# A change to a kernel

A Trainium2 kernel in raw Bass. Each change is traced through the code before it is run; then its result is given, and at the end why.

## The inputs

From the reference program:

~~~python
kernel_name = 'mk_macaron_d1_jaxref_r4_83dea8'
~~~

The reference program's inputs, by name, type and shape:

~~~text
L0_attn_x: float32 [4, 512, 512]
L0_attn_qkv_w: float32 [16, 48]
L0_attn_conv_w0: float32 [8, 1, 3, 3]
L0_attn_conv_b0: float32 [8]
L0_attn_conv_w1: float32 [8, 1, 3, 3]
L0_attn_conv_b1: float32 [8]
L0_attn_proj_w: float32 [16, 16]
L0_attn_proj_b: float32 [16]
L0_attn_ln_w: float32 [16]
L0_attn_ln_b: float32 [16]
L0_ffn_w12: float32 [8, 512, 512]
L0_ffn_w3: float32 [8, 512, 256]
L0_ffn_router_w: float32 [8, 512]
L0_ffn_expert_bias: float32 [8]
L0_ffn_sw1: float32 [2048, 512]
L0_ffn_sw2: float32 [2048, 512]
L0_ffn_sw3: float32 [512, 2048]
~~~

## The kernel

This version passes the check below. Parts that the changes do not touch are left out, as marked.

~~~python
from contextlib import ExitStack
import concourse.bass as bass
from concourse import mybir
ALU = mybir.AluOpType
ACT = mybir.ActivationFunctionType
AX = mybir.AxisListType
F32 = mybir.dt.float32
BF16 = mybir.dt.bfloat16
I32 = mybir.dt.int32
P = 128
EPS = 1e-5
class Count:
    def __init__(self, sem):
        self.sem = sem
        self.n = 0
class Own:
    def __init__(self, eng, count):
        self.eng, self.c, self.k = eng, count, 0
# ... lines 19 to 28 left out
def macaron(nc, x, wall, rwT, ebias, qkvw, projw, projb, convw, convb, lnw, lnb, out):
    ROWS, D = x.shape
    NDC = D // P
    E = rwT.shape[1]
    NU = (wall.shape[0] - 1) // 2
    WW = wall.shape[2]
    HC = 256
    KT = HC // P
    NT = ROWS // P
    IMG = 512
    TI = IMG // P
    IMAGES = ROWS // IMG
    NB = (2 * ROWS + E * (P - 1)) // P
    C = qkvw.shape[0]
    H = C // 2
    WL = 8
    NTOK = WL * WL
    PL = NTOK * H
    HALVES = 2 * IMAGES
    AP1 = NTOK * C
    SCALE = float(H) ** -0.5
    GU = 2 * NDC * HC
    W3OFF = GU
    PASSES = ((0, 0), (0, 1), (1, 0))
# ... lines 53 to 59 stand in the diff
    xln2 = nc.dram_tensor("xln2", [ROWS, D], F32).ap()
    attd = nc.dram_tensor("attd", [ROWS, D], F32).ap()
    x2d = nc.dram_tensor("x2d", [ROWS, D], F32).ap()
# ... lines 63 to 68 stand in the diff
        def sb(name, shape, dt=F32):
            return ctx.enter_context(nc.sbuf_tensor(name, shape, dt))
        banks = [ctx.enter_context(nc.psum_tensor(f"bank{i}", [P, 512], F32)) for i in range(8)]
        psG, psU, psD, psS = banks[0], banks[1], banks[2:6], banks[6:8]
        wr = sb("wr", [P, E, 2, WW], BF16)
        wb = sb("wb", [P, 2, 2, WW], BF16)
        xT = [sb(f"xT{i}", [P, 2, NDC, IMG], BF16) for i in range(2)]
        hs = sb("hs", [P, 2, 2, IMG], BF16)
        sgh = sb("sgh", [P, 2, IMG])
        rows = sb("rows", [P, 9, D])
        R_TOK, R_TMP, R_QKV = 2 * AP1, 3 * AP1, 4 * AP1
        R_SMALL = R_QKV + 2 * 6 * PL
        region = sb("region", [P, R_SMALL + 3 * NTOK])
        WIDE = 2 * AP1
# ... lines 83 to 108 left out
        scores = sb("scores", [P, NT, E])
# ... lines 110 to 113 left out
        def S(name):
            if name not in sems:
                sems[name] = Count(ctx.enter_context(nc.semaphore(name)))
            return sems[name]
        own = {n: S(f"own_{n}") for n in ("dve", "pool")}
        class Stage:
            def __init__(self, **adds):
                self.base = {n: S(n).n for n in adds}
                self.adds = adds
            def at(self, name, k):
                return self.base[name] + k
            def end(self):
                for n, k in self.adds.items():
                    S(n).n += k
        def words(at, n, dt=F32):
            a = region[:, at:at + n]
            return a if dt == F32 else a.bitcast(dt)
        def T(q):
            return rows[:, q, :]
        def wide(at):
            return words(at, WIDE, BF16).rearrange("p (a c r) -> p a c r", a=2, c=NDC)
# ... lines 135 to 139 left out
        in_block = smalls[:, 1344:1656].bitcast(BF16).rearrange("p (t k) -> p t k", t=NT)
# ... lines 141 to 147 stand in the diff
        def image_of(u):
            return u // IMAGES, u % IMAGES
        XT = [xT[0], xT[1], wide(0), wide(WIDE), xT[0], xT[1], xT[0], wide(0)]
# ... lines 151 to 153 left out
        def chunk(s):
            return order_of(s // UNIT)[s % UNIT // KT]
        raw = [words(R_QKV + q * WW, WW) for q in range(2)]
# ... lines 157 to 218 stand in the diff
        def load_gu(e, s):
            u, m = s // UNIT, s % UNIT // KT + 2
            w = order_of(u)[m]
            if u == 1:
                e.wait_ge(S(f"split_stored{w % 2}").sem, 16 * NU // 2)
            e.wait_ge(S("h_u").sem, s + 1)
            e.dma_start(wb[:, w % 2, :, 0:GU], wsplit[w, :, :, 0:GU]).then_inc(S(f"gu_loaded{w % 2}").sem, 16)
        def load_down(e, s):
            u, m = s // UNIT, s % UNIT // KT + 2
            w = order_of(u)[m]
            e.wait_ge(S("h_d").sem, 4 * (s + 1))
            e.dma_start(wb[:, w % 2, :, GU:WW], wsplit[w, :, :, GU:WW]).then_inc(S(f"down_loaded{w % 2}").sem, 16)
# ... lines 231 to 239 left out
        class Prep:
            def __init__(self, n):
                self.n, self.f, self.i, self.tt = n, n // NT, n % NT // TI, n % TI
                self.j = n - NT
                self.q = n % 2
                self.xr = T(4 + self.q) if self.f else T(n % 4)
                self.xc = T(6 + self.q)
                self.xT32 = T(8)
                self.to = XT[IMAGES * self.f + self.i]
                self.cols = slice(self.tt * P, (self.tt + 1) * P)
            def sp_load(self, e):
                n = self.n
                if not self.f:
                    if n >= 4:
                        e.wait_ge(S("p_xc").sem, n - 3)
                    e.dma_start(self.xr, x[row_of(n), :]).then_inc(S(f"x_loaded{n % 4}").sem, 16)
                    return
                if self.tt == 0:
                    e.wait_ge(S("t_stored").sem, HALF_MOVES * (2 * self.i + 2))
                if self.j >= 2:
                    e.wait_ge(S(f"p_x2st{self.q}").sem, 16 * (self.j // 2))
                e.wait_ge(S("p_xc").sem, n - 1)
                e.dma_start(self.xr, x1d[row_of(n), :]).then_inc(S(f"p_rows{self.q}").sem, 16)
                e.wait_ge(S("side_made").sem, piece("rows", n - 2))
                e.wait_ge(S(f"p_kept{self.q}").sem, kept(n - 2))
                e.dma_start(self.xc, attd[row_of(n), :]).then_inc(S(f"p_rows{self.q}").sem, 16)
            def sp_store(self, e):
                if self.f:
                    e.wait_ge(S("p_x2").sem, self.j + 1)
                    e.dma_start(x2d[row_of(self.n), :], self.xr).then_inc(S(f"p_x2st{self.q}").sem, 16)
                e.wait_ge(S("p_xc").sem, self.n + 1)
                e.dma_start(xnd[row_of(self.n), :], self.xc).then_inc(S(f"p_kept{self.q}").sem, 16)
# ... lines 272 to 299 left out
                    e.wait_ge(S("h_u").sem, UNIT * (self.i + 2 + 1))
# ... lines 301 to 303 left out
            def vec_low(self, e):
                e.wait_ge(S("side_read").sem, piece("rows", self.n))
                e.tensor_tensor(self.to[:, 1, :, self.cols], self.xT32.rearrange("p (c r) -> p c r", c=NDC),
                                self.to[:, 0, :, self.cols], ALU.subtract).then_inc(S("p_lo").sem, 1)
            def pe_logits(self, e, ps):
                e.wait_ge(S("side_read").sem, piece("rows", self.n))
# ... lines 310 to 313 left out
            def act_logits(self, e, ps):
                e.activation(scores[:, self.n % NT, :], ps[:, 0:E], ACT.Copy).then_inc(S("side_read").sem, 1)
# ... lines 316 to 321 left out
            e.tensor_scalar(mv[:, q, 1:2], mv[:, q, 1:2], EPS, None, ALU.add).then_inc(S(name).sem, 1)
# ... lines 323 to 385 stand in the diff
            for k in range(max(0, m - WAYS), m):
                e.wait_ge(S(f"c_out{k % WAYS}").sem, stored_value(k))
# ... lines 388 to 407 stand in the diff
                    for k in range(NB - 2, NB):
# ... lines 409 to 414 left out
            def sp_load(self, e):
# ... lines 416 to 421 stand in the diff
                    e.wait_ge(S("c_ln").sem, self.m + 1)
                    e.dma_start(xln2[self.rows, :], self.a).then_inc(S(f"c_out{self.q}").sem, 16)
            def vec_sum(self, e, o):
                n = self.m // WAYS + 1
                e.wait_ge(S(f"c_y{self.q}").sem, 32 * n)
                e.wait_ge(S(f"c_x{self.q}").sem, 16 * n)
                o.do(e.scalar_tensor_tensor(out=self.a, in0=self.a, scalar=coef[:, self.f, 0, self.t:self.t + 1], in1=self.r,
                                            op0=ALU.mult, op1=ALU.add))
                o.sync()
                e.scalar_tensor_tensor(out=self.r, in0=self.b, scalar=coef[:, self.f, 1, self.t:self.t + 1], in1=self.a,
                                       op0=ALU.mult, op1=ALU.add).then_inc(S("c_sum").sem, 1)
                if self.ln:
                    e.wait_ge(S("c_sum").sem, self.m + 1)
                    row_stats(e, o, self.r, 2 + self.m % 2, "c_var")
# ... lines 436 to 446 left out
        CHOSEN, WEIGHTS, PLACED = 19, 6, 41
        def advance(routing, n):
            for _ in range(n):
                next(routing)
# ... lines 451 to 487 left out
        def route(e, o, f):
            at = 0
# ... lines 490 to 599 left out
                e.dma_start(bias3[q:q + 1, :], bpart[q][0:1, :]).then_inc(S("bias_moved").sem, 16)
        def attention_constants(e, o):
            w4 = projf.rearrange("p (t c) -> p t c", t=8)
            full = [P, 8, C]
# ... lines 604 to 626 left out
            src = brow
            for q in range(3):
# ... lines 629 to 631 left out
                if q < 2:
# ... lines 633 to 635 left out
                    src = brest
# ... lines 637 to 649 stand in the diff
            loaded = None if n < 4 else TILE[n - 4][NORMED] + 1
            TILE.append((loaded, at, at + 1, (at + 2, 0), (at + 2, 3 if n < 4 else 4)))
# ... lines 652 to 679 stand in the diff
        def pieces_at(s, pos):
            return [(k, p[2:]) for k, p in enumerate(PIECES) if p[:2] == (s, pos)]
        def piece(kind, n, m=0):
            return PIECE_NO[kind, n, m] + 1
        def pieces_before(s):
            return sum(p[0] < s for p in PIECES)
        def lows_at(s, early):
            return [n for n, t in enumerate(TILE) if t[ROWS][0] == s and (t[ROWS][1] == 0) == early]
# ... lines 688 to 705 stand in the diff
        def works_at(h, s):
            return [w for w in WORKS if WORK_SLOT[h][w] == s]
        class Half:
            def __init__(self, h):
                self.h, self.b = h, h // 2
                q = h % 2
                at = R_QKV + q * 6 * PL
                self.qkv = words(at, 6 * PL)
                self.plane = [words(at + k * PL, PL) for k in range(6)]
                self.V, self.Q, self.K = ([self.plane[k] for k in pair] for pair in ((0, 5), (1, 3), (2, 4)))
                self.sco = words(q * AP1, AP1)
                self.s = [self.sco[:, r * PL:(r + 1) * PL] for r in range(2)]
                self.tok, self.tmp = words(R_TOK, AP1), words(R_TMP, AP1)
                self.inv = [words(R_SMALL + r * NTOK, NTOK) for r in range(2)]
                self.var = words(R_SMALL + 2 * NTOK, NTOK)
                self.sq, self.dl, self.back = (self.qkv[:, k * AP1:(k + 1) * AP1] for k in range(3))
                image = slice(self.b * IMG, (self.b + 1) * IMG)
                s0 = 8 * q
                self.img = xln2[image, :].rearrange("r c -> (r c)").rearrange(
                    "(s i g e) -> s g i e", s=16, i=WL, g=16)[s0:s0 + 8]
                self.res = attd[image, :].rearrange("r c -> (r c)").rearrange(
                    "(c s i e) -> i c s e", c=C, s=16, i=WL)[:, :, s0:s0 + 8, :]
            def sp_load(self, e):
                h = self.h
                if h < 2:
# ... lines 731 to 740 stand in the diff
            def sp_reload(self, e):
                e.wait_ge(S("side_made").sem, piece("qkv", min(self.h + 1, HALVES - 1), WL - 1))
# ... lines 743 to 745 left out
            def sp_store(self, e):
                e.wait_ge(S("side_read").sem, piece("out", self.h, 1))
                for i in range(WL):
                    e.dma_start(self.res[i], self.back[16 * i:16 * i + 16, :].rearrange("p (s e) -> p s e", s=8)
                                ).then_inc(S("t_stored").sem, 16)
# ... lines 751 to 757 left out
            def act_turn(self, e, m, ps):
                if m == 0:
# ... lines 760 to 766 stand in the diff
                e.matmul(ps[:, 0:3 * P], self.tok[:, g * P:(g + 1) * P], wqkv[:],
                         start=True, stop=True).then_inc(S("side_made").sem, 1)
            def act_qkv(self, e, g, ps):
# ... lines 770 to 772 left out
                first = self.qkv[:, 0:3 * PL].rearrange("p (a m) -> p a m", a=3)
# ... lines 774 to 777 left out
                e.activation(third[:, :, :, g], ps[:, 5 * n:6 * n].rearrange("p (j c) -> p j c", j=WL),
                             ACT.Copy).then_inc(S("side_read").sem, 1)
            def products(self, e, o, few, many):
                t = self.tmp.rearrange("p (w a b c) -> p w a b c", w=2, a=WL, b=WL)
                full = [P, 2, WL, WL, H]
# ... lines 783 to 785 left out
            def vec_work(self, e, o, kind, r, k):
                h = self.h
                two = slice(k * 2 * P // 2, (k + 1) * 2 * P // 2)
                if kind == "scores":
# ... lines 790 to 796 stand in the diff
                    o.do(e.tensor_reduce(self.s[r][:, two], self.tmp.rearrange("p (n c) -> p n c", c=H), AX.X, ALU.add))
                elif kind == "max":
# ... lines 799 to 802 left out
                    e.tensor_tensor(s3, s3, self.inv[r][:, :, None].to_broadcast([P, NTOK, WL]),
                                    ALU.subtract).then_inc(S("t_s").sem, 1)
# ... lines 805 to 861 left out
                    e.wait_ge(S("bias_moved").sem, 48)
# ... lines 863 to 869 left out
            def act_proj(self, e, k, ps):
                two = ps[:].rearrange("p (t s c) -> p t s c", s=2, c=C)
                cols = slice(k * 2 * P, (k + 1) * 2 * P)
# ... lines 873 to 904 left out
                mm.then_inc(S("side_made").sem, 1)
# ... lines 906 to 923 stand in the diff
            at[0] += n
            assert at[0] <= R_SMALL
# ... lines 926 to 935 left out
        with nc.Block() as blk:
            @blk.sync
# ... lines 938 to 950 stand in the diff
                        ev.sp_store_ln(e)
                    for c in combines(s):
                        c.sp_store(e)
# ... lines 954 to 956 left out
                    for p in preps(s, NORMED):
                        p.sp_store(e)
                    if s == UNIT:
# ... lines 960 to 981 stand in the diff
                    for m in range(WAYS):
                        Combine(NT * f + m).sp_load(e)
                for s in range(START, SLOTS_ALL):
# ... lines 985 to 993 stand in the diff
                e.wait_ge(S("router_loaded").sem, 16)
                e.wait_ge(S("ident_ready").sem, 1)
                def products(ps, s, gu, name, between):
                    w, k, xt = chunk(s), s % 2, XT_READ[s // UNIT]
                    i = 0
                    for c in range(NDC):
                        if c == NDC // 2:
                            sides(s, between)
                        for wp, xp in PASSES:
                            at = gu * NDC * HC + c * HC + k * P
                            m = e.matmul(ps[:], wb[:, w % 2, wp, at:at + P], xt[:, xp, c, :],
                                         start=(i == 0), stop=(i == 3 * NDC - 1))
                            i += 1
# ... lines 1007 to 1015 stand in the diff
                        at = W3OFF + k * D
                        m = e.matmul(psD[tt][:], hs[:, s % 2, hp, tt * P:(tt + 1) * P], wb[:, w % 2, wp, at:at + D],
                                     start=(first and i == 0), stop=(last and i == 2))
                    m.then_inc(S("h_d").sem, 1)
                def down_ready(s):
                    e.wait_ge(S("h_lo").sem, s + 1)
                    if s % 2 == 0:
                        if s < UNIT:
                            e.wait_ge(S("w_low").sem, split_done("down", chunk(s)))
# ... lines 1025 to 1061 left out
                            e.wait_ge(S("x_moved").sem, 16 * (u - 1))
                    if s % 2 == 0:
                        if s < UNIT:
                            e.wait_ge(S("w_low").sem, split_done("gu", chunk(s)))
# ... lines 1066 to 1092 left out
                def routed(f):
# ... lines 1094 to 1128 left out
                    def down_of(k):
# ... lines 1130 to 1133 left out
                        for kt in range(KT):
                            for wp, hp in PASSES:
                                at = W3OFF + kt * D
# ... lines 1137 to 1140 left out
                    e.wait_ge(S("p_slot").sem, f + 1)
# ... lines 1142 to 1148 stand in the diff
                            rows_T(k + 1)
# ... lines 1150 to 1161 left out
            def _(e):
                def load(dst, src):
                    e.dma_start(dst, src).then_inc(c_in.sem, 16)
# ... lines 1165 to 1206 left out
                def slot(s):
# ... lines 1208 to 1218 left out
                    if s >= 0:
                        e.wait_ge(S("h_mul").sem, s + 1)
                        if s >= 2:
                            e.wait_ge(S("h_d").sem, 4 * (s - 1))
                        e.activation(hs[:, s % 2, 0, :], sgh[:, s % 2, :], ACT.Copy).then_inc(S("h_hi").sem, 1)
                        if reload_after(s):
                            load_gu(e, s)
# ... lines 1226 to 1235 stand in the diff
                            Half(h).act_root(e)
# ... lines 1237 to 1240 left out
                    for f in range(2):
                        if s == SIGMOID_SLOT[f]:
                            e.wait_ge(S("side_read").sem, piece("logits", NT * (f + 1) - 1))
                            e.activation(scores[:], scores[:], ACT.Sigmoid).then_inc(S("p_sc").sem, 1)
                def routed(f):
                    def rows_hi(k):
# ... lines 1247 to 1249 left out
                        e.activation(xsT[k % 2][:, 0, :], psX[:], ACT.Copy).then_inc(S("r_hi").sem, 1)
# ... lines 1251 to 1304 left out
                        e.wait_ge(S("w_low").sem, len(SPLITS))
# ... lines 1306 to 1347 left out
            def _(e):
                o = Own(e, own["dve"])
                e.wait_ge(S("ident_ready").sem, 1)
                routing = [None, None]
                def slot(s):
# ... lines 1353 to 1356 left out
                        e.wait_ge(S("h_u").sem, s + 1)
# ... lines 1358 to 1379 left out
                    for f in range(2):
                        k = s - ROUTE_SLOT[f]
                        if k == 0:
# ... lines 1383 to 1397 stand in the diff
                            Half(h).vec_spread(e, o)
                    for h in range(HALVES):
                        for kind, r, k in works_at(h, s):
                            Half(h).vec_work(e, o, kind, r, k)
                    for h in range(HALVES):
# ... lines 1403 to 1409 stand in the diff
                                        ALU.subtract).then_inc(S("r_lo").sem, 1)
                    def hidden(k):
# ... lines 1412 to 1414 left out
                        e.tensor_tensor(hf[k % 2], psH[k % 2][:, HC:2 * HC], sg[k % 2], ALU.mult).then_inc(
                            S("r_mul").sem, 1)
                        e.wait_ge(S("r_hbh").sem, NB * f + k + 1)
                        e.tensor_tensor(hb[k % 2][:, 1, :], hf[k % 2], hb[k % 2][:, 0, :],
                                        ALU.subtract).then_inc(S("r_hbl").sem, 1)
# ... lines 1420 to 1432 left out
                for s in range(START, SLOTS_ALL):
# ... lines 1434 to 1440 stand in the diff
    import numpy as np
# ... lines 1442 to 1444 left out
    B, R, D = L0_attn_x.shape
    E = L0_ffn_w12.shape[0]
    NU = L0_ffn_sw1.shape[0] // 256
# ... lines 1448 to 1476 left out
~~~

## The check

Each version is built for the chip and then run in the instruction-level simulator with its race detector on. The run must end, and the outputs must be finite and agree with the reference within bounds. A version can fail by a data race, a semaphore race, a deadlock, NaN or inf, wrong values, a read of memory that it has not written, or a refusal by the build. The simulator fills memory that was never written with NaN and refuses most reads of bytes that still belong to an earlier tile.

## Change 1, to the kernel above

~~~diff
--- before.py
+++ after.py
@@ -53,7 +53,7 @@
     UNIT = NU * KT
     UNITS = 2 * IMAGES
     SLOTS_ALL = UNITS * UNIT
-    ROUTED_AT = (2 * UNIT, 7 * UNIT)
+    ROUTED_AT = (UNIT + 8, 7 * UNIT + 4)
     assert W3OFF + KT * D == WW and NB == 39 and UNIT == 16 and NU == E and NT == 16
     x1p = nc.dram_tensor("x1p", [ROWS, D], F32).ap()
     x1d = nc.dram_tensor("x1d", [ROWS, D], F32).ap()
@@ -63,6 +63,7 @@
     x2p = nc.dram_tensor("x2p", [ROWS, D], F32).ap()
     xnd = nc.dram_tensor("xnd", [ROWS, D], F32).ap()
     sorted_y = nc.dram_tensor("sorted_y", [NB * P, D], F32).ap()
+    xT3d = nc.dram_tensor("xT3d", [P, 2, NDC, IMG], BF16).ap()
     wsplit = nc.dram_tensor("wsplit", [NU, P, 2, WW], BF16).ap()
     ctx = ExitStack()
     with ctx:
@@ -141,7 +142,7 @@
         named = smalls[:, 1664:2288].bitcast(BF16).rearrange("p (t k) -> p t k", t=NT)
         lists = smalls[:, 2288:2444].rearrange("p (h k) -> p h k", h=2)
         blocks, row = smalls[:, 2444:2460], smalls[:, 2460:2476]
-        SCRATCH = wr[:, E - 2].rearrange("p a w -> p (a w)").bitcast(F32)
+        SCRATCH = wr[:, E - 1].rearrange("p a w -> p (a w)").bitcast(F32)
         projf, pbf, cbcol, mean8, bprod, brow, brest = (SCRATCH[:, a:a + n] for a, n in (
             (0, P), (P, P), (2 * P, 1), (2 * P + 8, 8), (3 * P, P), (D, 4 * P), (2 * D, 4 * P)))
         bpart = [SCRATCH[:, (3 + q) * D:(3 + q) * D + 2 * P].bitcast(BF16) for q in range(3)]
@@ -157,62 +158,65 @@
         SPLITS = []
         for w in range(NU):
             SPLITS += [(2 * w - 2, "gu", w), (2 * w - 1, "down", w)]
-        SPLITS += [(UNIT + 2 * ex, "expert", ex) for ex in range(E)]
+        for ex in range(E):
+            at = 2 * ex + 4 if ex < E - 1 else UNIT + 3
+            SPLITS += [(at, "gu", NU + ex), (at + 1, "down", NU + ex)]
+        SPLITS.sort(key=lambda p: p[0])
         SPLIT_NO = {(kind, n): k for k, (_, kind, n) in enumerate(SPLITS)}
         def splits_at(s):
             return [(kind, n) for at, kind, n in SPLITS if at == s]
         def split_part(kind, n):
-            if kind == "expert":
-                return wr[:, n], slice(0, WW)
-            return wb[:, n % 2], slice(0, GU) if kind == "gu" else slice(GU, WW)
+            cols = slice(0, GU) if kind == "gu" else slice(GU, WW)
+            return (wr[:, n - NU] if n >= NU else wb[:, n % 2]), cols
+        def raw_of(n):
+            if NU <= n < NU + E - 2:
+                return wr[:, n - NU + 1].rearrange("p a w -> p (a w)").bitcast(F32)
+            return raw[n % 2]
         def raw_wait(e, kind, n):
-            q = n % 2
-            if kind == "expert":
-                e.wait_ge(S(f"raw_gu_loaded{q}").sem, 16 * (NU // 2 + n // 2 + 1))
-                e.wait_ge(S(f"raw_down_loaded{q}").sem, 16 * (NU // 2 + n // 2 + 1))
+            if n >= NU:
+                e.wait_ge(S(f"expert_loaded{n - NU}").sem, 16)
             elif kind == "gu":
-                e.wait_ge(S(f"raw_gu_loaded{q}").sem, 16 * (n // 2 + 1))
+                e.wait_ge(S(f"raw_gu_loaded{n % 2}").sem, 16 * (n // 2 + 1))
             else:
-                e.wait_ge(S(f"raw_down_loaded{q}").sem, 16 * (n // 2 + 1))
+                e.wait_ge(S(f"raw_down_loaded{n % 2}").sem, 16 * (n // 2 + 1))
         def act_split(e, kind, n):
             dst, cols = split_part(kind, n)
             raw_wait(e, kind, n)
-            if kind == "gu" and n >= 2:
+            if kind == "gu" and 2 <= n < NU:
                 e.wait_ge(S("h_u").sem, 2 * n - 2)
                 e.wait_ge(S(f"split_stored{n % 2}").sem, 16 * (n // 2))
-            if kind == "down" and n >= 2:
+            if kind == "down" and 2 <= n < NU:
                 e.wait_ge(S("h_d").sem, 4 * (2 * n - 2))
-            e.activation(dst[:, 0, cols], raw[n % 2][:, cols], ACT.Copy).then_inc(S("w_high").sem, 1)
+            if kind == "gu" and NU < n < NU + E - 1:
+                e.wait_ge(S("w_low").sem, split_done("down", n - 1))
+            if kind == "gu" and n == NU + E - 1:
+                e.wait_ge(S("bias_moved").sem, 48)
+            e.activation(dst[:, 0, cols], raw_of(n)[:, cols], ACT.Copy).then_inc(S("w_high").sem, 1)
         def vec_split(e, kind, n):
             dst, cols = split_part(kind, n)
             e.wait_ge(S("w_high").sem, SPLIT_NO[kind, n] + 1)
-            e.tensor_tensor(dst[:, 1, cols], raw[n % 2][:, cols], dst[:, 0, cols], ALU.subtract).then_inc(S("w_low").sem, 1)
+            e.tensor_tensor(dst[:, 1, cols], raw_of(n)[:, cols], dst[:, 0, cols], ALU.subtract).then_inc(S("w_low").sem, 1)
         def split_done(kind, n):
             return SPLIT_NO[kind, n] + 1
-        def load_raw(e, kind, n):
+        def load_raw(e, n):
             q = n % 2
-            if kind == "expert":
-                last = ("down", NU - 2 + q) if n < 2 else ("expert", n - 2)
-                row = 2 * n + 1
-            else:
-                last = ("down", n - 2)
-                row = 2 * n
-            if kind == "expert" or n >= 2:
-                e.wait_ge(S("w_low").sem, split_done(*last))
-            src = wall[row:row + 1].rearrange("o p w -> (o p) w")
+            src = wall[2 * n if n < NU else 2 * (n - NU) + 1].rearrange("p w -> p w")
+            if 2 <= n < NU or n >= NU + E - 2:
+                e.wait_ge(S("w_low").sem, split_done("down", n - 2 if n < NU else n - E))
+            if n >= NU:
+                e.dma_start(raw_of(n), src).then_inc(S(f"expert_loaded{n - NU}").sem, 16)
+                return
             e.dma_start(raw[q][:, 0:GU], src[:, 0:GU]).then_inc(S(f"raw_gu_loaded{q}").sem, 16)
             e.dma_start(raw[q][:, GU:WW], src[:, GU:WW]).then_inc(S(f"raw_down_loaded{q}").sem, 16)
         def store_split(e, w):
             e.wait_ge(S("w_low").sem, split_done("down", w))
             e.dma_start(wsplit[w], wb[:, w % 2]).then_inc(S(f"split_stored{w % 2}").sem, 16)
         def raws_at(s):
-            if 0 <= s < UNIT and s % 2 == 0:
-                w = s // 2 + 2
-                return [("shared", w)] if w < NU else [("expert", w - NU)]
-            if UNIT <= s < 2 * UNIT - 2 and s % 2 == 1:
-                n = (s - UNIT) // 2 + 2
-                return [("expert", n)] if n < E else []
-            return []
+            if s % 2 == 0 and 0 <= s < 2 * (NU - 2):
+                return [s // 2 + 2]
+            if s % 2 == 1 and 0 < s < 2 * (E - 2):
+                return [NU + s // 2]
+            return [NU + E - 2] if s == 2 * NU - 4 else [NU + E - 1] if s == 2 * NU - 2 else []
         def chunk_loaded(u, m):
             w = order_of(u)[m]
             return w % 2, 16 * (3 * (u - 1) + (m - 2) // 2 + 1)
@@ -323,63 +327,73 @@
         def pool_root(e, q, var, root, n):
             e.wait_ge(S(var).sem, n + 1)
             e.tensor_tensor(rstd[:, q, :], mv[:, q, 1:2], nhalf[:], ALU.pow).then_inc(S(root).sem, 1)
-        EV_STORED = [16, 32, 64, 96, 112, 128, 144, 160]
+        EVACS = [(UNIT, 0, x, x1p, False), (ROUTED_AT[0], 1, x, x1p, False), (2 * UNIT, 1, x1p, x1d, True),
+                 (3 * UNIT, 2, x1p, x1d, True), (4 * UNIT, 3, x1p, x1d, True), (5 * UNIT, 0, x2d, x2p, False),
+                 (6 * UNIT, 1, x2d, x2p, False), (7 * UNIT, 2, x2d, x2p, False), (ROUTED_AT[1], 3, x2d, x2p, False),
+                 (8 * UNIT, 3, None, out, False)]
+        EV_AT = [ev[0] for ev in EVACS]
+        EV_STORED = [16 * (v + 1 + sum(ev[4] for ev in EVACS[:v + 1])) for v in range(len(EVACS))]
+        EV_LOAD = [at - 5 for at in EV_AT]
+        EV_LOAD[1], EV_LOAD[2], EV_LOAD[8] = EV_AT[1] - 4, EV_AT[2] - 2, EV_AT[8] - 3
+        LAST = len(EVACS) - 1
         class Evac:
-            def __init__(self, u):
-                self.u = u
-                self.f, self.i = image_of(u)
-                self.ln = self.f == 0 and self.i >= 2
-                if self.f == 0:
-                    self.src, self.dst = (x, x1p) if self.i < 2 else (x1p, x1d)
-                else:
-                    self.src, self.dst = (x2d, x2p) if self.i < 3 else (x2p, out)
+            def __init__(self, v):
+                self.v = v
+                self.end, self.i, self.src, self.dst, self.ln = EVACS[v]
+                self.k = sum(ev[4] for ev in EVACS[:v])
+            def tile(self, tt):
+                return T((5, 8, 2, 6)[tt] if self.v == LAST else tt)
             def rows(self, tt):
                 return slice(self.i * IMG + tt * P, self.i * IMG + (tt + 1) * P)
             def sp_load(self, e):
-                u = self.u
-                if u == 0:
+                v = self.v
+                if v == 0:
                     e.wait_ge(S("p_xc").sem, NT)
-                elif u == 2 or u == 7:
-                    combined(e, NT if u == 2 else 2 * NT)
+                elif v in (2, 3):
+                    combined(e, NT // 2 * (v - 1))
                 else:
-                    evacuated(e, u - 1)
+                    evacuated(e, v - 1)
                 for tt in range(TI):
                     e.dma_start(T(tt), self.src[self.rows(tt), :]).then_inc(S(f"ev_x{tt}").sem, 16)
             def vec_sum(self, e, o):
-                u = self.u
+                v = self.v
                 for tt in range(TI):
-                    e.wait_ge(S(f"ev_x{tt}").sem, 16 * (u + 1))
-                    e.wait_ge(S("h_d").sem, 4 * (UNIT * (u + 1) - 1) + tt + 1)
-                    e.scalar_tensor_tensor(out=T(tt), in0=psD[tt][:], scalar=0.5, in1=T(tt), op0=ALU.mult,
+                    t = self.tile(tt)
+                    if v == LAST:
+                        e.wait_ge(S("c_sum").sem, 2 * NT - TI + tt + 1)
+                    else:
+                        e.wait_ge(S(f"ev_x{tt}").sem, 16 * (v + 1))
+                    e.wait_ge(S("h_d").sem, 4 * (self.end - 1) + tt + 1)
+                    e.scalar_tensor_tensor(out=t, in0=psD[tt][:], scalar=0.5, in1=t, op0=ALU.mult,
                                            op1=ALU.add).then_inc(S("ev").sem, 1)
                 if self.ln:
                     for tt in range(TI):
-                        e.wait_ge(S("ev").sem, 4 * u + tt + 1)
+                        e.wait_ge(S("ev").sem, 4 * v + tt + 1)
                         row_stats(e, o, T(tt), 4 + tt, "ev_var")
             def pool_rstd(self, e):
                 for tt in range(TI):
-                    pool_root(e, 4 + tt, "ev_var", "ev_rstd", 4 * (self.i - 2) + tt)
+                    pool_root(e, 4 + tt, "ev_var", "ev_rstd", 4 * self.k + tt)
             def vec_norm(self, e):
                 for tt in range(TI):
-                    e.wait_ge(S("ev_rstd").sem, 4 * (self.i - 2) + tt + 1)
-                    e.wait_ge(S(f"ev_stored{tt}").sem, EV_STORED[self.u] - 16)
+                    e.wait_ge(S("ev_rstd").sem, 4 * self.k + tt + 1)
+                    e.wait_ge(S(f"ev_stored{tt}").sem, EV_STORED[self.v] - 16)
                     e.tensor_scalar(T(tt), T(tt), mv[:, 4 + tt, 0:1], rstd[:, 4 + tt, :], ALU.subtract,
                                     ALU.mult).then_inc(S("ev_ln").sem, 1)
             def sp_store(self, e):
                 for tt in range(TI):
-                    e.wait_ge(S("ev").sem, 4 * self.u + tt + 1)
-                    e.dma_start(self.dst[self.rows(tt), :], T(tt)).then_inc(S(f"ev_stored{tt}").sem, 16)
+                    e.wait_ge(S("ev").sem, 4 * self.v + tt + 1)
+                    e.dma_start(self.dst[self.rows(tt), :], self.tile(tt)).then_inc(S(f"ev_stored{tt}").sem, 16)
             def sp_store_ln(self, e):
                 for tt in range(TI):
-                    e.wait_ge(S("ev_ln").sem, 4 * (self.i - 2) + tt + 1)
+                    e.wait_ge(S("ev_ln").sem, 4 * self.k + tt + 1)
                     e.dma_start(xln2[self.rows(tt), :], T(tt)).then_inc(S(f"ev_stored{tt}").sem, 16)
-        def evacuated(e, u):
+        def evacuated(e, v):
             for tt in range(TI):
-                e.wait_ge(S(f"ev_stored{tt}").sem, EV_STORED[u])
+                e.wait_ge(S(f"ev_stored{tt}").sem, EV_STORED[v])
         WAYS = 3
-        COMBINE_ORDER = [list(range(NT)), list(range(12, NT)) + list(range(12))]
+        KEPT = 2 * NT - TI
         def combine_stores(m):
-            return 2 if m < 8 else 1
+            return 2 if m < TI else 1 if m < KEPT else 0
         def stored_value(m):
             return 16 * sum(combine_stores(k) for k in range(m % WAYS, m + 1, WAYS))
         def combined(e, m):
@@ -388,20 +402,26 @@
         class Combine:
             def __init__(self, m):
                 self.m, self.f, self.q = m, m // NT, m % WAYS
-                self.t = COMBINE_ORDER[self.f][m % NT]
+                self.t = m % NT
                 self.i = self.t // TI
-                self.ln = m < 8
+                self.ln = m < TI
                 self.a, self.b, self.r = (T(3 * self.q + k) for k in range(3))
+                if m == 2 * NT - 1:
+                    self.r = T(6)
                 if self.f == 0:
-                    self.src, self.dst = (x1p, x1d) if self.i < 2 else (x, x1p)
+                    self.src, self.dst = ((x1p, x1d), (x1p, x1p), (x, x1p), (x, x1p))[self.i]
                 else:
-                    self.src, self.dst = (x2p, out) if self.i < 3 else (x2d, x2p)
+                    self.src, self.dst = (x2p, out)
                 self.rows = slice(self.t * P, (self.t + 1) * P)
             def free(self, e):
                 if self.m % NT < WAYS:
-                    evacuated(e, 6 if self.f else 1)
+                    evacuated(e, 8 if self.f else 1)
                     e.wait_ge(S("p_slot").sem, self.f + 1)
+                elif self.m == 2 * NT - 1:
+                    e.wait_ge(S("c_sum").sem, 2 * NT - 2)
                 else:
+                    if self.f == 0 and 8 <= self.m < 8 + WAYS:
+                        evacuated(e, 2)
                     e.wait_ge(S(f"c_out{self.q}").sem, stored_value(self.m - WAYS))
             def pool_gather(self, e):
                 if self.m % NT == 0:
@@ -416,6 +436,8 @@
                 self.free(e)
                 e.dma_start(self.r, self.src[self.rows, :]).then_inc(S(f"c_x{self.q}").sem, 16)
             def sp_store(self, e):
+                if self.m >= KEPT:
+                    return
                 e.wait_ge(S("c_sum").sem, self.m + 1)
                 e.dma_start(self.dst[self.rows, :], self.r).then_inc(S(f"c_out{self.q}").sem, 16)
                 if self.ln:
@@ -637,13 +659,13 @@
             e.engine_nop().then_inc(S("bias_parts").sem, 1)
             yield
         HALF_MOVES = 16 * 8
-        BIAS_SLOT, BIAS_STEPS = UNIT + 3, (3, 3, 2, 2, 2, 2, 2, 2)
+        BIAS_SLOT, BIAS_STEPS = UNIT - 2, (5, 5, 4, 4)
         CONST_SLOT = 2
         LOADED, STATS, NORMED, ROWS, LOGITS = range(5)
-        D_SLOT = [ROUTED_AT[0] + 4 + 15 * h // 2 for h in range(HALVES)]
+        D_SLOT = [ROUTED_AT[0] + 5 + 35 * h // 4 for h in range(HALVES)]
         B_SLOT = D_SLOT[1:] + [D_SLOT[-1] + 8]
-        NORM_SLOT = [b + 2 for b in B_SLOT[:-1]] + [B_SLOT[-1] + 1]
-        OUT_AT = [((n + 1, 0), (n + 1, 2)) for n in NORM_SLOT]
+        NORM_SLOT = [b + 2 for b in B_SLOT[:-1]] + [B_SLOT[-1] + 2]
+        OUT_AT = [((n + 1, 4), (n + 1, 5)) for n in NORM_SLOT]
         TILE = []
         for n in range(NT):
             at = n - 7 if n < 4 else n - 4
@@ -652,28 +674,28 @@
         for i in range(IMAGES):
             ready = OUT_AT[2 * i + 1][1][0] + 1
             if i < IMAGES - 1:
-                for at in (ready + 1, ready + 2, ready + 4, ready + 5):
-                    TILE.append((max(at - 1, ready) if at > ready + 2 else ready, at, at + 1, (at + 2, 0), (at + 2, 4)))
+                for k, at in enumerate((ready + 1, ready + 2, ready + 4, ready + 5)):
+                    TILE.append((at - 1 if k else ready, at, at + 1, (at + 2, 0), (at + 2, 4)))
             else:
-                for at in (ready, ready + 1):
-                    TILE.append((at, at, at, (at + 1, 0), (at + 1, 1)))
-                    TILE.append((at, at, at, (at + 1, 2), (at + 1, 4)))
+                for at in (ready + 1, ready + 2):
+                    TILE.append((at - 1, at, at, (at + 1, 1), (at + 1, 2)))
+                    TILE.append((at - 1, at, at, (at + 1, 3), (at + 1, 5)))
         START = TILE[0][STATS]
-        SIGMOID_SLOT = [TILE[NT * f + NT - 1][LOGITS][0] + (f == 0) for f in range(2)]
+        SIGMOID_SLOT = [TILE[NT * f + NT - 1][LOGITS][0] for f in range(2)]
         ROUTE_SLOT = [s + 1 for s in SIGMOID_SLOT]
-        LIST_SLOT = [s + 3 for s in ROUTE_SLOT]
-        assert LIST_SLOT[1] + 3 < ROUTED_AT[1]
+        LIST_SLOT = [s + 4 for s in ROUTE_SLOT]
+        assert all(LIST_SLOT[f] + 3 < ROUTED_AT[f] for f in range(2))
         PIECES = [t[ROWS] + ("rows", n, 0) for n, t in enumerate(TILE)]
         PIECES += [t[LOGITS] + ("logits", n, 0) for n, t in enumerate(TILE)]
-        PIECES += [(ROUTE_SLOT[f] + 1, 1 if f else 3, "ranks", f, 0) for f in range(2)]
-        PIECES += [(LIST_SLOT[f] + 1 + k, 1, "list", f, k) for f in range(2) for k in range(2)]
+        PIECES += [(ROUTE_SLOT[f] + 1, 3, "ranks", f, 0) for f in range(2)]
+        PIECES += [(LIST_SLOT[f] + 1 + k, 4, "list", f, k) for f in range(2) for k in range(2)]
         PIECES += [(BIAS_SLOT - 1, 5, "bias", 0, 0)]
         for h in range(HALVES):
             d, b, end = D_SLOT[h], B_SLOT[h], h == HALVES - 1
             PIECES += [(d - 2, m, "turn", h, m) for m in range(2)]
             PIECES += [(d - 2, 2 + g, "qkv", h, g) if g < 4 else (d - 1, g - 4, "qkv", h, g) for g in range(WL)]
-            PIECES += [(b, m if end else 3 + 2 * m, "back", h, m) for m in range(2)]
-            PIECES += [(b, 2 + k, "proj", h, k) if end else (b + 1, (0, 1, 3, 4)[k], "proj", h, k) for k in range(4)]
+            PIECES += [(b, 4 + m, "back", h, m) for m in range(2)]
+            PIECES += [(b + 1, (0, 1, 3, 4)[k], "proj", h, k) for k in range(4)]
             PIECES += [OUT_AT[h][m] + ("out", h, m) for m in range(2)]
         PIECES.sort(key=lambda p: p[:2])
         PIECE_NO = {p[2:]: k for k, p in enumerate(PIECES)}
@@ -688,18 +710,29 @@
         WORKS = [("scores", 0, x) for x in range(4)] + [("max", 0, 0)] + [("scores", 1, x) for x in range(4)] + [
             ("max", 1, 0), ("sums", 0, 0)] + [("values", 0, x) for x in range(4)] + [("sums", 1, 0)] + [
             ("values", 1, x) for x in range(4)] + [("merge", 0, 0)]
-        SHARE = {"scores": 2.5, "values": 2.5, "max": 1.5, "sums": 1.2, "merge": 2.8}
-        NORM_SHARE = 5.0
+        SHARE = {"scores": 2.5, "values": 2.6, "max": 1.5, "sums": 1.3, "merge": 2.8}
+        PE_SHARE = {"rows": 0.7, "logits": 0.6, "turn": 0.7, "qkv": 0.65, "back": 0.7, "proj": 1.2, "out": 0.7}
+        def spare(h, s):
+            left = 7.5 - 0.8 + sum(PE_SHARE.get(p[2], 1.0) for p in PIECES if p[0] == s)
+            left -= sum(2.2 * (t[STATS] == s) + 0.6 * (t[NORMED] == s) + 0.7 * (t[ROWS][0] == s) for t in TILE)
+            left -= 5.5 * (s in NORM_SLOT) + 2.8 * (s in EV_AT)
+            left -= sum((1.5 + 2.0 * (m < TI)) * (at == s) for m, at in enumerate(COMBINE_SLOT))
+            return max(left, 0.5)
+        COMBINE_SLOT = [ROUTED_AT[0] + 2 * (m // 3) + m % 3 // 2 for m in range(8)]
+        COMBINE_SLOT += [2 * UNIT + 3 + 2 * (m // 3) + m % 3 // 2 for m in range(8)]
+        COMBINE_SLOT += [ROUTED_AT[1] + 2 * (m // 3) + m % 3 // 2 for m in range(NT)]
         WORK_SLOT = []
-        for d, b in zip(D_SLOT, B_SLOT):
-            full = (sum(SHARE[w[0]] for w in WORKS) + NORM_SHARE) / (b - d)
-            at, used = d, 0.0
+        for h, (d, b) in enumerate(zip(D_SLOT, B_SLOT)):
+            left = [spare(h, s) for s in range(d, b)]
+            rate = sum(left) / sum(SHARE[w[0]] for w in WORKS)
+            at, room, done = d, left[0], 0.0
             WORK_SLOT.append({})
             for w in WORKS:
-                if used + SHARE[w[0]] / 2 > full and at < b - 1:
-                    at, used = at + 1, used - full
-                    used += NORM_SHARE if at == d + 2 else 0
-                used += SHARE[w[0]]
+                cost = SHARE[w[0]] * rate
+                while done + cost / 2 > room and at < b - 1:
+                    at += 1
+                    room += left[at - d]
+                done += cost
                 WORK_SLOT[-1][w] = at
         EXP_SLOT = [[at["max", r, 0] + 1 for r in range(2)] for at in WORK_SLOT]
         CONV_SLOT = EXP_SLOT
@@ -731,10 +764,10 @@
                     e.wait_ge(S("x_moved").sem, 16)
                 else:
                     e.wait_ge(S("side_made").sem, piece("out", h - 2, 1))
-                if h < 4:
+                if h < 2:
                     combined(e, 2 * h + 2)
                 else:
-                    evacuated(e, self.b)
+                    evacuated(e, self.b + 1)
                 for s in range(8):
                     e.dma_start(self.sco[16 * s:16 * s + 16, :].rearrange("p (i e) -> p i e", i=WL),
                                 self.img[s]).then_inc(S("t_x").sem, 16)
@@ -760,7 +793,7 @@
                     if self.h >= 2:
                         e.wait_ge(S("t_out").sem, self.h - 1)
                     elif self.h == 0:
-                        e.wait_ge(S("x_moved").sem, 32)
+                        e.wait_ge(S("x3_kept").sem, 16)
                 e.activation(self.tok[:, m * 512:(m + 1) * 512], ps[:], ACT.Copy).then_inc(S("side_read").sem, 1)
             def pe_qkv(self, e, g, ps):
                 e.wait_ge(S("side_read").sem, piece("turn", self.h, g // 4))
@@ -790,7 +823,7 @@
                     if r == 0 and k == 0:
                         e.wait_ge(S("side_read").sem, piece("qkv", h, WL - 1))
                         if h == 0:
-                            e.wait_ge(S("x_moved").sem, 32)
+                            e.wait_ge(S("x3_kept").sem, 16)
                     q = self.Q[r][:, two].rearrange("p (w a c) -> p w a c", w=2, a=WL)[:, :, :, None, :]
                     kk = self.K[r][:, two].rearrange("p (w b c) -> p w b c", w=2, b=WL)[:, :, None, :, :]
                     self.products(e, o, q, kk)
@@ -906,18 +939,14 @@
             def act_out(self, e, m, ps):
                 dst = self.back.rearrange("p (g j) -> p j g", j=WL)[:, 4 * m:4 * m + 4, :]
                 e.activation(dst, ps[:].rearrange("p (j g) -> p j g", j=4), ACT.Copy).then_inc(S("side_read").sem, 1)
-        COMBINE_SLOT = []
-        for base in ROUTED_AT:
-            COMBINE_SLOT += [base + 2 * (m // 3) + (m % 3) // 2 for m in range(NT)]
         def preps(s, stage):
             return [Prep(n) for n in range(2 * NT) if TILE[n][stage] == s]
         def combines(s):
             return [Combine(m) for m in range(2 * NT) if COMBINE_SLOT[m] == s]
         def evac_after(s):
-            return [Evac(s // UNIT - 1)] if s > 0 and s % UNIT == 0 and s not in ROUTED_AT else []
+            return [Evac(v) for v, at in enumerate(EV_AT) if at == s and s not in ROUTED_AT]
         def evac_ln_at(s):
-            u = s // UNIT - 1
-            return [Evac(u)] if s % UNIT == 1 and u in (2, 3) else []
+            return [Evac(v) for v, at in enumerate(EV_AT) if at + 1 == s and EVACS[v][4]]
         at = [R_QKV]
         def take(n, dt=F32):
             a = words(at[0], n, dt)
@@ -938,13 +967,14 @@
             def _(e):
                 for n in range(4):
                     Prep(n).sp_load(e)
-                load_raw(e, "shared", 0)
-                load_raw(e, "shared", 1)
+                load_raw(e, 0)
+                load_raw(e, 1)
                 def slot(s):
                     for p in preps(s, LOADED):
                         p.sp_load(e)
-                    if s >= 0 and s % UNIT == 11:
-                        Evac(s // UNIT).sp_load(e)
+                    for v in range(LAST):
+                        if s == EV_LOAD[v]:
+                            Evac(v).sp_load(e)
                     for ev in evac_after(s):
                         ev.sp_store(e)
                     for ev in evac_ln_at(s):
@@ -960,22 +990,24 @@
                         e.wait_ge(S("p_lo").sem, NT)
                         e.wait_ge(S("h_u").sem, UNIT)
                         e.dma_start(xT[0][:], wide(0)).then_inc(S("x_moved").sem, 16)
+                        e.dma_start(xT3d, wide(WIDE)).then_inc(S("x3_kept").sem, 16)
+                    if s == 2 * UNIT + 1:
+                        e.wait_ge(S("x3_kept").sem, 16)
+                        e.wait_ge(S("h_u").sem, 2 * UNIT)
+                        e.dma_start(xT[1][:], xT3d).then_inc(S("x_moved").sem, 16)
                     if 0 <= s < UNIT and s % 2 == 0:
                         store_split(e, s // 2)
-                    for kind, n in raws_at(s):
-                        load_raw(e, kind, n)
+                    for n in raws_at(s):
+                        load_raw(e, n)
                     for h in range(HALVES):
-                        if s == D_SLOT[h] - 3:
+                        if s == D_SLOT[h] - (3 if h < 1 else 4):
                             Half(h).sp_load(e)
                         if s == B_SLOT[h]:
                             Half(h).sp_reload(e)
                         if s == OUT_AT[h][1][0]:
                             Half(h).sp_store(e)
                 def routed(f):
-                    Evac(6 if f else 1).sp_store(e)
-                    if f == 0:
-                        e.wait_ge(S("h_u").sem, 2 * UNIT)
-                        e.dma_start(xT[1][:], wide(WIDE)).then_inc(S("x_moved").sem, 16)
+                    Evac(8 if f else 1).sp_store(e)
                     for k in range(NB):
                         e.wait_ge(S("r_yo").sem, NB * f + k + 1)
                         e.dma_start(sorted_y[k * P:(k + 1) * P, :], yo[k % 2]).then_inc(S(f"y_stored{k % 2}").sem, 16)
@@ -985,9 +1017,9 @@
                     if s in ROUTED_AT:
                         routed(ROUTED_AT.index(s))
                     slot(s)
-                Evac(UNITS - 1).sp_store(e)
-                evacuated(e, UNITS - 1)
-                combined(e, 2 * NT)
+                Evac(LAST).sp_store(e)
+                evacuated(e, LAST)
+                combined(e, KEPT)
             @blk.tensor
             def _(e):
                 expert = {}
@@ -1007,9 +1039,9 @@
                     m.then_inc(S(name).sem, 1)
                 def down(s, tt):
                     w, k = chunk(s), s % 2
-                    first, last = s % UNIT == 0, s % UNIT == UNIT - 1
+                    first, last = s == 0 or s in EV_AT, s + 1 in EV_AT
                     if first and s:
-                        e.wait_ge(S("ev").sem, 4 * (s // UNIT - 1) + tt + 1)
+                        e.wait_ge(S("ev").sem, 4 * EV_AT.index(s) + tt + 1)
                     if s in ROUTED_AT and tt >= 2:
                         e.wait_ge(S("r_yo").sem, NB * (ROUTED_AT.index(s) + 1))
                     for i, (wp, hp) in enumerate(PASSES):
@@ -1142,7 +1174,7 @@
                     e.wait_ge(S("w_low").sem, len(SPLITS))
                     e.wait_ge(S("side_read").sem, pieces_before(ROUTED_AT[f]))
                     e.wait_ge(S("h_mul").sem, ROUTED_AT[f])
-                    e.wait_ge(S("ev").sem, 4 * (6 if f else 1) + 4)
+                    e.wait_ge(S("ev").sem, 4 * (8 if f else 1) + 4)
                     rows_T(0)
                     for k in range(NB):
                         if k + 1 < NB:
@@ -1226,10 +1258,8 @@
                     for kind, n in splits_at(s):
                         act_split(e, kind, n)
                     const_load(s - CONST_SLOT)
-                    if s == BIAS_SLOT + 8:
+                    if s == BIAS_SLOT + len(BIAS_STEPS):
                         bias_move(e)
-                    if s == UNIT + 2 * (E - 2) - 1:
-                        e.wait_ge(S("bias_moved").sem, 48)
                     sides(s, 4)
                     for h in range(HALVES):
                         if s == NORM_SLOT[h]:
@@ -1383,15 +1413,15 @@
                             if f == 0:
                                 e.wait_ge(c_in.sem, CONSTS)
                             routing[f] = route(e, o, f)
-                        if 0 <= k <= 2:
-                            advance(routing[f], (CHOSEN, WEIGHTS + PLACED // 3, PLACED - PLACED // 3)[k])
+                        if 0 <= k <= 3:
+                            advance(routing[f], (CHOSEN, WEIGHTS, PLACED // 2, PLACED - PLACED // 2)[k])
                         if 0 <= s - LIST_SLOT[f] <= 1:
                             vec_list(e, o, f, s - LIST_SLOT[f])
-                        if s == LIST_SLOT[f] + 2:
+                        if s == LIST_SLOT[f] + 3:
                             vec_idx(e, o, f)
                     if s == BIAS_SLOT:
                         routing.append(attention_constants(e, o))
-                    if BIAS_SLOT <= s < BIAS_SLOT + 8:
+                    if BIAS_SLOT <= s < BIAS_SLOT + len(BIAS_STEPS):
                         advance(routing[2], BIAS_STEPS[s - BIAS_SLOT])
                     for h in range(HALVES):
                         if s == NORM_SLOT[h]:
@@ -1403,7 +1433,7 @@
                         if s == NORM_SLOT[h]:
                             Half(h).vec_finish(e, o)
                 def routed(f):
-                    Evac(6 if f else 1).vec_sum(e, o)
+                    Evac(8 if f else 1).vec_sum(e, o)
                     def rows_lo(k):
                         e.wait_ge(S("r_hi").sem, NB * f + k + 1)
                         e.tensor_tensor(xsT[k % 2][:, 1, :], psX[:], xsT[k % 2][:, 0, :],
@@ -1434,7 +1464,7 @@
                     if s in ROUTED_AT:
                         routed(ROUTED_AT.index(s))
                     slot(s)
-                Evac(UNITS - 1).vec_sum(e, o)
+                Evac(LAST).vec_sum(e, o)
 def kernel(L0_attn_x, L0_attn_qkv_w, L0_attn_conv_w0, L0_attn_conv_b0, L0_attn_conv_w1, L0_attn_conv_b1, L0_attn_proj_w,
            L0_attn_proj_b, L0_attn_ln_w, L0_attn_ln_b, L0_ffn_w12, L0_ffn_w3, L0_ffn_router_w, L0_ffn_expert_bias,
            L0_ffn_sw1, L0_ffn_sw2, L0_ffn_sw3):
~~~

### Trace

1. The hunks in order.
- ROUTED_AT becomes (24, 116), with UNIT=16 and NT=16.
- A new DRAM tensor `xT3d` appears.
- SCRATCH moves from `wr[:, 6]` to `wr[:, 7]`.
- The expert splits become gu/down pairs at slots 4 to 20. The raw data of experts 0..5 sits in `wr[1..6]`, with one `expert_loaded` semaphore per expert.
- Evac becomes a table of ten entries with new EV_STORED and EV_LOAD.
- Combine uses natural order, LN for m<4, and KEPT=28 stored combines.
- The bias, half, tile, list and piece slots move, and WORK_SLOT is reweighted.
- `x3_kept` replaces the `x_moved` 32 guards.
- SP reloads `xT[1]` at slot 33.
- The down groups open and close at EV_AT.
- The routing generator is advanced over four slots.

2. Expert splits: does a high part overwrite raw data that is still needed? Expert ex writes `wr[ex]` and reads `wr[ex+1]`. For n=9, dst `wr[1]` held the raw of n=8, and `NU < n < NU + E - 1` waits for `split_done("down", 8)`. A middle trip is n=12, dst `wr[4]`, waiting on n=11. n=14 writes `wr[6]`, where n=13's raw sat, after `split_done("down", 13)`, and reads `raw[0]`. n=15 writes `wr[7]`, which is SCRATCH, after `bias_moved` 48. Raw loads reach `wr[6]` at most, so SCRATCH is untouched by them.

3. Raw loads: `raws_at` gives shared 2..7 at even slots 0..10, experts 8..13 at odd slots 1..11, n=14 at 12 and n=15 at 14. n=14 waits on `split_done("down", 14 - 8 = 6)`, the last reader of `raw[0]`; n=15 waits on 7, the last reader of `raw[1]`. Expert ex loads at 2ex+1 and splits at 2ex+4, so each producer is issued first. `wall` row 2(n−8)+1 is the expert row, as before. Numbering by sorted SPLITS matches the issue order on both engines, since `splits_at` walks the same list.

4. Bias: BIAS_STEPS sums to 18 before (3+3+2·6) and after (5+5+4+4). `bias_move` is at 14+4=18 and the expert 7 split at 19, so Act does not wait ahead of its own issue.

5. Image 3's tile: at slot 16 SP stores `wide(WIDE)` after `p_lo` 16. Words 2048..4095 are `tok` and `tmp`; their first writers, `act_turn` of half 0 and the first `scores`, both wait `x3_kept` 16. The reload into `xT[1]` waits `x3_kept` and `h_u` 32, so unit 1's reads are finished. Its increment brings `x_moved` to 32, which the unit 3 wait `16 * (u - 1)` names. No other DMA shares `x3_kept`.

6. Evac values: EV_STORED is 16, 32, 64, 96, 128, 144, 160, 176, 192, 208, counting one store each plus an LN store for v=2, 3, 4. Loads fall at 11, 20, 30, 43, 59, 75, 91, 107, 113. v=1 closes a half group at 24 into x1p; combines 4..7 add to x1p; v=2 waits `combined(8)`, adds the second half and writes x1d. `down` restarts at s=24 after `ev` 4·1+tt+1 and at 116 after 4·8+tt+1. Routed PE waits `ev` 8 and 36, which v=1 and v=8 supply. Attention for images 1, 2 and 3 waits `evacuated(b+1)`, which is v=2, 3, 4: the right entries.

7. Last evacuation: v=9 uses T(5), T(8), T(2), T(6). Combine 28 has q=1 and r=T5; 29 has q=2 and T8; 30 has q=0 and T2; 31 is redirected to T6. T6 was `a` of combine 29, and the load waits `c_sum` 30. T3 and T4, which 31 also fills, were last read by 28, covered by the same count. Nothing stores 28..31, and the final wait is `combined(28)`, over m=25, 26, 27. The values agree.

8. Could Combine 8 block SP? Combines 0..7 have slots 24, 24, 25, 26, 26, 27, 28, 28; combines 8..15 run from 35 to 39. `free` for 8..10 adds `evacuated(e, 2)`, whose stores SP issues at 32 and 33. If the load of m+3 were issued at m's slot, SP would stop at 27 on a store of its own. The issuing lines, 954 to 956, are left out, and so is the pool's placing of gather 8, whose engine also makes `ev_rstd`. This stays open and is the largest deadlock risk.

9. v=8 reads x2d of image 3 at slot 113 after `evacuated(7)`. Are the x2d stores for j=14 and 15, issued at slot 104, awaited? Prep's `p_x2st` wait covers only j−2, so j=12 and 13 are covered by the loads of 14 and 15. The Trainium skill's DMA page says one issuing engine's completions are not FIFO. The old combine 18 read tile 14 after `evacuated(6)` and `p_slot` 2; any order carried by `p_slot` is in left-out code, and v=8 no longer waits for it. This is a possible race, not settled by the printed lines.

10. Routing for phase 0: logits at (13,4), sigmoid at 13, route 14..17, list 18 and 19, index at 21, below 24. The steps 19+6+20+21=66 equal the old total. Phase 1: D[7]=29+61=90, B=98, NORM=100, OUT=101, ready=102; tiles at 103 and 104, logits up to (105,5), sigmoid 105, list 110, index 113 < 116. Sigmoid needs Act to process position 5 earlier in slot 105. Lines 1237 to 1240 stand between and are left out.

11. Half order: D is 29, 37, 46, 55, 64, 72, 81, 90. Half 0 loads at 26 with `combined(2)`, half 1 at 33 with `combined(4)`; those combines are at 24..26. `merge` is capped at b−1 and NORM is b+2. Image 0's second-phase rows start at slot 50, after SP passed `combined(16)` at 43, so T(4..8) are free.

12. Weighing: the printed lines close the weight aliasing, the image 3 round trip, the semaphore totals and the in-place last image. The riskiest new access is the expert high part written over the previous expert's raw tile, closed by `split_done("down", n - 1)`. Two places stay open on left-out lines: SP's load of combine 8 (a hang, met first) and x2d tiles 14 and 15 (a race). Neither follows with certainty, so the forecast leans narrowly to a pass, with deadlock the main alternative.

Verdict before the run: it passes the check (chance of passing: 54 in 100).

### Result

The version deadlocked.

~~~text
DeadlockException: Deadlock detected!
simulate(): machine quiescent with 38 timeline(s) still parked — deadlock:
  core 0 I-10793: parked on SemWait { wait: SyncWait { sync_type: semaphore, id: 112, ant_name: Some("p_xc"), wait_mode: sem_ge_imm, wait_value: Some(31), wait_reg: None }, receive_overhead_ns: 29 }
  core 0 I-18326: parked on SemWait { wait: SyncWait { sync_type: semaphore, id: 153, ant_name: Some("side_made"), wait_mode: sem_ge_imm, wait_value: Some(209), wait_reg: None }, receive_overhead_ns: 4 }
  core 0 I-19765: parked on SemWait { wait: SyncWait { sync_type: semaphore, id: 200, ant_name: Some("p_var"), wait_mode: sem_ge_imm, wait_value: Some(31), wait_reg: None }, receive_overhead_ns: 35 }
[cut]
~~~

## Trying a fix

`p_xc` 31 is the count for tile 30, and `p_var` 31 its statistics; `side_made` 209 is piece rows 30, at (105, 1). So tile 30 was likely never loaded. `ready` is 102. The change's `at - 1` loads tiles 30 and 31 in slot 103, where tiles 28 and 29 are normed. SP's slot runs every `sp_load` before any `sp_store`. Tile 30's load waits `p_x2st0` for 112, seven stores, the seventh being tile 28's, which stands later in SP's own program. Before the change, loads came one slot after those stores. Only the second pair needs to return to slot `at`; the middle images' loads follow the stores they wait for. For step 9's doubt about the x2d stores, entry 8 now also waits both counts at 128.

~~~diff
--- before.py
+++ after.py
@@ -354,4 +354,7 @@
                 else:
                     evacuated(e, v - 1)
+                    if v == 8:
+                        for q in range(2):
+                            e.wait_ge(S(f"p_x2st{q}").sem, 16 * (NT // 2))
                 for tt in range(TI):
                     e.dma_start(T(tt), self.src[self.rows(tt), :]).then_inc(S(f"ev_x{tt}").sem, 16)
@@ -678,7 +681,7 @@
                     TILE.append((at - 1 if k else ready, at, at + 1, (at + 2, 0), (at + 2, 4)))
             else:
-                for at in (ready + 1, ready + 2):
-                    TILE.append((at - 1, at, at, (at + 1, 1), (at + 1, 2)))
-                    TILE.append((at - 1, at, at, (at + 1, 3), (at + 1, 5)))
+                for k, at in enumerate((ready + 1, ready + 2)):
+                    TILE.append((at - 1 + k, at, at, (at + 1, 1), (at + 1, 2)))
+                    TILE.append((at - 1 + k, at, at, (at + 1, 3), (at + 1, 5)))
         START = TILE[0][STATS]
         SIGMOID_SLOT = [TILE[NT * f + NT - 1][LOGITS][0] for f in range(2)]
~~~

Tiles 28 and 29 still load in slot 102 and are stored in 103; tiles 30 and 31 load in 104, after those stores. Entry 8's waits name stores issued by slot 104, so they cannot block slot 113. Open risks are Vector's wait in slot 104 for a load that needs rows 29 at position 3, the sigmoid in slot 105 after logits at position 5, and the second routed phase, which the hang hid. A pass is likelier than not. Chance of passing: 72 in 100.

The patched version passed the check.

The run confirms the slot change: the deadlock is gone, though no chip ran it. It gives up the earlier loads of tiles 30 and 31. Entry 8's two `p_x2st` waits are order beyond what the deadlock needs, and no run tested them alone. "SP's slot runs every `sp_load` before any `sp_store`" is false: `Half(h).sp_load(e)` stands after those stores; `Prep` loads do come first. No printed message names the load of tile 30 itself; that it is never issued follows from the printed `sp_load`, where the wait for `p_x2st0` at 112 stands before the `dma_start`.

## Why change 1 failed

A queue cannot get past a wait that only its own later instruction meets. The rule comes from the code: SP runs one program in order. Before the change the last image's tiles had `LOADED` at `at`, so their loads stood at least a slot after the stores that they count. A chip would likely hang too (not run); the Trainium skill's page on debugging hangs lists unsatisfiable semaphore waits as a cause.

The trace in hindsight. Step 10 computed the right slots, "tiles at 103 and 104", but never ran `LOADED` against `NORMED` for the rows `(at - 1, at, at, ...)`. Step 9 quoted the very wait, saying "j=12 and 13 are covered by the loads of 14 and 15", and used it as protection without asking whether SP could meet it. Step 12 left only two places open, both on left-out lines, and so missed this cycle. Step 3's "loads at 2ex+1 and splits at 2ex+4" holds only for experts 0 to 5; experts 6 and 7 load at 12 and 14 and split from 16 and 19, which is still load first.

Putting the `LOADED` loop beside the `NORMED` loop for slot 103 shows the cycle in printed lines.

Step 8 named combine 8 as the largest deadlock risk and step 12 as one met first; the patched version keeps those lines and passes, so that suspicion was not the fault. For step 9's possible race on `x2d` tiles 14 and 15 the patched version adds explicit waits, but no run reported that race, so nothing shows that the waits were needed.

To carry over. When a change moves a load earlier in a software-pipelined schedule, list the load's waits. Check that every counted store which the load's own queue issues stands before the load in that queue's program, down to the order of the loops inside one slot. Check also that no store on another queue waits in turn for something behind the load.
